# A change to a kernel

A Trainium2 kernel in raw Bass. Each change is traced through the code before it is run; then its result is given, and at the end why.

## The inputs

From the reference program:

~~~python
kernel_name = 'mk_adaln_d1_jaxref_r4_8c4886'
_drawn_inputs = setup_inputs
def setup_inputs(seed: int=0):
    np.random.seed(seed)
    _w = jnp.asarray
    def _L0_attn_setup():
        import jax, jax.numpy as jnp
        import numpy as np
        B, S, D = (4, 512, 256)
        key = jax.random.key(seed)
        k1, k2 = jax.random.split(key)
        x = jax.random.normal(k1, (B, S, D), dtype=jnp.float32)
        W = jax.random.normal(k2, (2 * D, D), dtype=jnp.float32) * 0.02
        return {'x': x, 'W': W}
    _L0_attn_in = _L0_attn_setup()
    def _L0_ffn_setup():
        import jax, jax.numpy as jnp
        import numpy as np
        H = 256
        I = 128
        E = 32
        TOP_K = 6
        N_GROUP = 8
        TOPK_GROUP = 4
        SCALE = 2.5
        N_SHARED = 2
        SI = I * N_SHARED
        B, S = (2, 256)
        key = jax.random.key(seed)
        ks = jax.random.split(key, 8)
        x = jax.random.normal(ks[0], (B, S, H), jnp.float32)
        gate_weight = jax.random.normal(ks[1], (E, H), jnp.float32) * 0.02
        e_score_correction_bias = jax.random.normal(ks[2], (E,), jnp.float32) * 0.01
        experts_gate_up = jax.random.normal(ks[3], (E, 2 * I, H), jnp.float32) * 0.02
        experts_down = jax.random.normal(ks[4], (E, H, I), jnp.float32) * 0.02
        shared_gate_w = jax.random.normal(ks[5], (SI, H), jnp.float32) * 0.02
        shared_up_w = jax.random.normal(ks[6], (SI, H), jnp.float32) * 0.02
        shared_down_w = jax.random.normal(ks[7], (H, SI), jnp.float32) * 0.02
        return {'x': x, 'gate_weight': gate_weight, 'e_score_correction_bias': e_score_correction_bias, 'experts_gate_up': experts_gate_up, 'experts_down': experts_down, 'shared_gate_w': shared_gate_w, 'shared_up_w': shared_up_w, 'shared_down_w': shared_down_w}
    _L0_ffn_in = _L0_ffn_setup()
    _L0_c = _w((lambda *s: np.random.randn(*s).astype(np.float32) * 0.05)(8, 256))
    _L0_wmod = _w((lambda *s: np.random.randn(*s).astype(np.float32) * 0.05)(256, 6 * 256) * 256 ** (-0.5))
    _d = {'L0_attn_x': _L0_attn_in['x'], 'L0_attn_W': _L0_attn_in['W'], 'L0_ffn_gate_weight': _L0_ffn_in['gate_weight'], 'L0_ffn_e_score_correction_bias': _L0_ffn_in['e_score_correction_bias'], 'L0_ffn_experts_gate_up': _L0_ffn_in['experts_gate_up'], 'L0_ffn_experts_down': _L0_ffn_in['experts_down'], 'L0_ffn_shared_gate_w': _L0_ffn_in['shared_gate_w'], 'L0_ffn_shared_up_w': _L0_ffn_in['shared_up_w'], 'L0_ffn_shared_down_w': _L0_ffn_in['shared_down_w'], 'L0_c': _L0_c, 'L0_wmod': _L0_wmod}
    _x0 = _d['L0_attn_x']
    _d['L0_attn_x'] = jax.random.normal(jax.random.fold_in(jax.random.key(seed), 1), (8, 512, 256), dtype=_x0.dtype)
    del _x0
    return _d
def setup_inputs(seed=0):
    import zlib
    import numpy as np
    out = dict(_drawn_inputs(seed))
    spreads = {}
    factors = {'L0_ffn_gate_weight': 8.0,
     'L0_ffn_e_score_correction_bias': 8.0,
     'L0_ffn_experts_gate_up': 8.0,
     'L0_ffn_experts_down': 8.0,
     'L0_ffn_shared_gate_w': 8.0,
     'L0_ffn_shared_up_w': 8.0,
     'L0_ffn_shared_down_w': 8.0}
    for name, (base, spread) in spreads.items():
        noise = np.random.default_rng([zlib.crc32(name.encode()), seed]).standard_normal(out[name].shape)
        drawn = base * np.exp(spread * noise) if base else spread * noise
        out[name] = jnp.asarray(drawn.astype(out[name].dtype))
    for name, factor in factors.items():
        out[name] = (out[name] * factor).astype(out[name].dtype)
    return out
~~~

## The kernel

This version passes the check below. Parts that the changes do not touch are left out, as marked.

~~~python
from contextlib import ExitStack
import concourse.bass as bass
from concourse import mybir
P = 128
ALU = mybir.AluOpType
ACT = mybir.ActivationFunctionType
AX = mybir.AxisListType
F32 = mybir.dt.float32
BF16 = mybir.dt.bfloat16
I32 = mybir.dt.int32
U32 = mybir.dt.uint32
LN_EPS = 1e-5
MIN_GATE = 0.25
MASKED = -1e30
N_GROUP, TOPK_GROUP, TOP_K, ROUTE_SCALE = 8, 4, 6, 2.5
SA, CA, GA, SB, CB, GB = range(6)
RSQRT_SEED = 0x5F3759DF
NEWTON = 3
XG = 8
YT = 8
def build_adaln_block(nc, x, wT, gateT, bias, guT, dnT, sguT, sdnT, cT, wmod, out):
    B, S, D = x.shape
    E = gateT.shape[1]
    I = dnT.shape[1]
    SI = sdnT.shape[0]
    KD = D // P
    KI = SI // P
    NT = S // P
    T = B * S
    NM = 6 * D
    EG = E // N_GROUP
    CAP = T + P
    ROWS = E * CAP + P
    ROW = D + 3 * TOP_K
    BLOCKS = T * TOP_K // P + E
    NH = -(-BLOCKS // P)
    with ExitStack() as ctx:
        def sb(name, shape, dt=F32):
            return ctx.enter_context(nc.sbuf_tensor(name, shape, dt))
        def sem(name):
            return ctx.enter_context(nc.semaphore(name))
# ... lines 42 to 50 left out
        earlier = sb("earlier", [P, P], BF16)
        ones_bf = sb("ones_bf", [P, P], BF16)
        upto = sb("upto", [E, E])
        before = sb("before", [P, N_GROUP, N_GROUP])
# ... lines 55 to 61 left out
        def early(free, parts=P):
            view = dn_s[:].rearrange("p e d -> p (e d)")[0:parts, taken[0]:taken[0] + free]
            taken[0] += free
            return view
        wT_s = early(KD * 2 * D).rearrange("p (k n) -> p k n", k=KD)
        mod = early(NM, B)
        sign = early(2 * D, B).rearrange("p (j d) -> p j d", j=2)
        u = [early(D) for t in range(NT)]
        t1 = early(D)
# ... lines 71 to 75 left out
        cT_s = sb("cT_s", [P, KD, B])
        silu_c = sb("silu_c", [P, KD, B])
        sig_c = sb("sig_c", [P, KD, B])
        bc = [sb(f"bc{p}", [P, 5, D]) for p in (0, 1)]
# ... lines 80 to 87 left out
        KT = sb("KT", [P, KD, S])
        V = sb("V", [P, NT, D])
# ... lines 90 to 117 left out
        cum = sb("cum", [P, E])
        cum_ex = sb("cum_ex", [P, E])
        hit = sb("hit", [P, E])
        e_f = sb("e_f", [P, NH])
        skipped = sb("skipped", [P, NH])
        valid = sb("valid", [P, NH])
        r1 = sb("r1", [P, NH])
        r2 = sb("r2", [P, NH])
        table_f = sb("table_f", [P, NH])
        table_e = sb("table_e", [P, NH], I32)
        table_r = sb("table_r", [P, NH], I32)
        base_i = sb("base_i", [P, E], I32)
        expert_row = bc[0][0:1, 0, 0:NH * P].bitcast(I32)
        start_row = bc[0][0:1, 1, 0:NH * P].bitcast(I32)
        expert_bc = bc[0][:, 2, 0:NH * P]
        xg = [rows[n // NT][:, n % NT, :] for n in range(XG)]
        yb = [h[n // NT][:, n % NT, :] for n in range(XG)]
        xgT = [V[:, n, :] for n in (0, 1)]
        sg = [h2T[:, 0, P * n:P * (n + 1)] for n in (0, 1)]
        hs = [h2T[:, 0, P * (n + 2):P * (n + 3)] for n in (0, 1)]
        hsT = [h2T[:, 1, P * n:P * (n + 1)] for n in (0, 1)]
        found = sb("found", [P, XG, 2])
        match = sb("match", [P, 2, 2, TOP_K])
        dest = [sb(f"place{n}", [P, 1], I32) for n in range(XG)]
        wmod_s = gu_s[:, 0, 0:KD * NM // (2 * I), :].rearrange("p a n -> p (a n)").rearrange(
            "p (k n) -> p k n", k=KD)
        mod_dram = nc.dram_tensor("mod_dram", [B, NM], F32)
        sorted_dram = nc.dram_tensor("sorted_dram", [ROWS, ROW], F32)
        y_dram = nc.dram_tensor("y_dram", [T * TOP_K, D], F32)
        expert_dram = nc.dram_tensor("expert_dram", [NH * P], I32)
        start_dram = nc.dram_tensor("start_dram", [NH * P], I32)
        expert_f_dram = nc.dram_tensor("expert_f_dram", [NH * P], F32)
        bank = [ctx.enter_context(nc.psum_tensor(f"bank{i}", [P, 512], F32)) for i in range(8)]
        w_loaded = sem("w_loaded")
        experts_loaded = sem("experts_loaded")
        down_loaded = sem("down_loaded")
        c_loaded = sem("c_loaded")
        wmod_first = sem("wmod_first")
        wmod_rest = sem("wmod_rest")
        x_loaded = [sem("x_loaded0"), sem("x_loaded1")]
        x_rest_loaded = sem("x_rest_loaded")
        mod_first_ready = sem("mod_first_ready")
        bc_first = [sem("bc_first0"), sem("bc_first1")]
        mod_stored = sem("mod_stored")
        bc_loaded = [sem("bc_loaded0"), sem("bc_loaded1")]
        gb_loaded = sem("gb_loaded")
        pool_const = sem("pool_const")
        consts_ready = sem("consts_ready")
        exp_c_ready = sem("exp_c_ready")
        silu_c_steps = sem("silu_c_steps")
        mod_mm = sem("mod_mm")
        mod_steps = sem("mod_steps")
        mod_ready = sem("mod_ready")
        sums_ahead = sem("sums_ahead")
        stat_steps = sem("stat_steps")
        attend_steps = sem("attend_steps")
        choose_steps = sem("choose_steps")
        place_steps = sem("place_steps")
        rank_steps = sem("rank_steps")
        share_steps = sem("share_steps")
        front_scaled = sem("front_scaled")
        norm2_scaled = sem("norm2_scaled")
        front_normal = sem("front_normal")
        norm2_normal = sem("norm2_normal")
        h_ready = sem("h_ready")
        h_turned = sem("h_turned")
        hT_ready = sem("hT_ready")
# ... lines 185 to 243 left out
        def apart(eng):
            eng.sem_inc(waits_apart, 1)
        def run_batches(eng, front, attention):
            front(0, 0, 0)
            attention(0, 0, 0, False, True)
            attention(1, 0, 1, True, True)
            with eng.Fori(1, B // 2 - 1) as m:
                attention(2 * m, m, 0, True, True)
                attention(2 * m + 1, m, 1, True, True)
            attention(B - 2, B // 2 - 1, 0, True, True)
            attention(B - 1, B // 2 - 1, 1, True, False)
        def attended_in(i):
            return bank[7 if i < NT - 1 else 5]
        def turned_in(i):
            return bank[6 if i < NT - 1 else 4]
        def first_slot(b):
            return 0 if isinstance(b, int) and b == 0 else NT
        def chain(eng, steps, base):
            done = [0]
            def link(ins):
                done[0] += 1
                ins.then_inc(steps, 1)
                eng.wait_ge(steps, base + done[0])
            link.done = done
            return link
        def run_blocks(eng, stages, skew, begin_turn=None):
            deep = max(skew)
            def one(r, q, k):
                for stage, s in zip(stages, skew):
                    if isinstance(r, int) and not 0 <= r - s < BLOCKS:
                        continue
                    stage(r - s, q + (k - s) // XG, (k - s) % XG, k - s)
# ... lines 276 to 287 left out
        def tile_of(buf, b, i):
            return buf[:, bass.ds(NT * b + i, 1), :].rearrange("p a d -> p (a d)")
# ... lines 290 to 294 left out
        def run_tiles(eng, stages):
            with eng.Fori(0, B * NT // YT) as m:
                for k in range(YT + len(stages) - 1):
                    for s, stage in enumerate(stages):
                        if 0 <= k - s < YT:
                            stage(YT * m + k - s, m, k - s)
        def load_outputs(eng, n, k):
            src = y_dram[bass.ds(n * (P * TOP_K), P * TOP_K), :].rearrange("(p j) d -> p (j d)", j=TOP_K)
            eng.dma_start(yt[k], src).then_inc(y_loaded[k], 16)
        def store_tile(eng, n):
            eng.dma_start(out.rearrange("b s d -> (b s) d")[bass.ds(n * P, P), :], tile_of(xs, 0, n)
                          ).then_inc(out_stored, 16)
        def write_pads(eng, engine, half):
            eng.wait_ge(base_ready, 1)
            with eng.Fori(0, E // 8) as q:
                _, last_rows = nc.values_load_multi_w_load_instructions(
                    base_i[0:1, bass.ds(4 * q + half * (E // 2), 4)], (engine,), min_val=0, max_val=ROWS - P)
                for row in last_rows:
                    eng.dma_start(sorted_dram[bass.ds(row, P), :], pad[:]).then_inc(padded, 16)
        block = ctx.enter_context(nc.Block())
        @block.sync
        def _(sp):
            pieces = lambda a: a.rearrange("(k p) n -> p k n", p=P)
            sp.dma_start(cT_s[:], pieces(cT)).then_inc(c_loaded, 16)
            sp.dma_start(wmod_s[:, :, 0:2 * D], pieces(wmod)[:, :, 0:2 * D]).then_inc(wmod_first, 16)
            for b in range(2):
                sp.dma_start(xs[:, NT * b:NT * (b + 1), :],
                             x[b].rearrange("(t p) d -> p t d", p=P)).then_inc(x_loaded[b], 16)
            sp.dma_start(wT_s, pieces(wT)).then_inc(w_loaded, 16)
            sp.dma_start(wmod_s[:, :, 2 * D:], pieces(wmod)[:, :, 2 * D:]).then_inc(wmod_rest, 16)
            sp.dma_start(gateT_s[:], pieces(gateT)).then_inc(w_loaded, 16)
            sp.dma_start(bias_s[:, 0, :], bias.partition_broadcast(P)).then_inc(w_loaded, 16)
            sp.wait_ge(mod_first_ready, 1)
            sp.dma_start(mod_dram[:, 0:2 * D], mod[:, 0:2 * D]).then_inc(mod_stored, 16)
            sp.wait_ge(mod_stored, 16)
            for b in range(2):
                sp.dma_start(bc[b][:, 0:2, :].rearrange("p a d -> p (a d)"),
                             mod_dram[b, 0:2 * D].partition_broadcast(P)).then_inc(bc_first[b], 16)
            sp.wait_ge(mod_ready, 1)
            sp.dma_start(mod_dram[:, 2 * D:], mod[:, 2 * D:]).then_inc(mod_stored, 16)
            sp.wait_ge(mod_stored, 16 * 2)
            for b in range(2):
                sp.dma_start(bc[b][:, 2:, :].rearrange("p a d -> p (a d)"),
                             mod_dram[b, 2 * D:GB * D].partition_broadcast(P)).then_inc(bc_loaded[b], 16)
            for b in range(2, B):
                sp.dma_start(xs[:, NT * b:NT * (b + 1), :],
                             x[b].rearrange("(t p) d -> p t d", p=P)).then_inc(x_rest_loaded, 16)
            sp.dma_start(gb_all[:], mod_dram[:, GB * D:].partition_broadcast(P)).then_inc(gb_loaded, 16)
            sp.dma_start(sgu_s[:], sguT.rearrange("(k p) n -> p k n", p=P)).then_inc(experts_loaded, 16)
            sp.dma_start(sdn_s[:], sdnT.rearrange("(k p) n -> p k n", p=P)).then_inc(experts_loaded, 16)
# ... lines 345 to 364 left out
            def first_rows_of_turn(q):
                _, regs = nc.values_load_multi_w_load_instructions(
                    start_row[0:1, bass.ds(q * XG, XG)], (mybir.EngineType.SP,), min_val=0, max_val=ROWS - P)
                first_row.update(enumerate(regs))
            def load_rows(i, q, n, at):
                if not (isinstance(i, int) and i < XG):
                    sp.wait_ge(xg_turned, i - XG + 1)
                    apart(sp)
                    sp.wait_ge(dest_ready, i - XG + 1)
                    apart(sp)
                sp.dma_start(xg[n], sorted_dram[bass.ds(first_row[at], P), :]).then_inc(xg_loaded[n], 16)
# ... lines 376 to 387 left out
        def _(pool):
# ... lines 389 to 402 left out
            g.affine_select(out=ident[:], in_=ident[:], compare_op=ALU.not_equal, fill=1.0, base=0,
                            pattern=[[-1, P]], channel_multiplier=1)
            g.affine_select(out=causal[:], in_=causal[:], compare_op=ALU.is_ge, fill=MASKED, base=0,
                            pattern=[[-1, P]], channel_multiplier=1)
            g.affine_select(out=before[:], in_=before[:], compare_op=ALU.is_gt, fill=0.0, base=0,
                            pattern=[[1, N_GROUP], [-1, N_GROUP]], channel_multiplier=0)
            g.affine_select(out=earlier[:], in_=earlier[:], compare_op=ALU.is_gt, fill=0.0, base=0,
                            pattern=[[1, P]], channel_multiplier=-1)
            g.affine_select(out=upto[:], in_=upto[:], compare_op=ALU.is_ge, fill=0.0, base=0,
                            pattern=[[1, E]], channel_multiplier=-1).then_inc(pool_const, 1)
            pool.wait_ge(pool_const, 2)
            g.tensor_copy(base[:], area[:])
            g.tensor_copy(ident_bf[:], ident[:]).then_inc(consts_ready, 1)
            def front(b, m, p):
                for t in range(NT):
                    pool.wait_ge(front_normal, NT * b + t + 1)
                    apart(pool)
                    g.tensor_tensor(h[p][:, t, :], u[t], bc[p][:, SA, :], ALU.add).then_inc(h_ready, 1)
            def scatter(b, p, tiles):
                pool.wait_ge(pos_ready, b + 1)
                apart(pool)
                for t in tiles:
                    for j in range(TOP_K):
                        g.indirect_dma_start(
                            out=sorted_dram[:, :], out_offset=bass.IndirectOffsetOnAxis(
                                ap=pos[p][:, t, j:j + 1].bitcast(U32), axis=0),
                            in_=rows[p][:, t, :], in_offset=None).then_inc(scattered[p], 16)
            def attention(b, m, p, late, more):
                if more:
                    front(b + 1, None, 1 - p)
                if not (isinstance(b, int) and b < 2):
                    scatter(b - 2, p, LATER)
                    pool.wait_ge(scattered[p], 16 * NT * TOP_K * m)
                    apart(pool)
                for t in range(NT):
                    pool.wait_ge(norm2_normal, NT * b + t + 1)
                    apart(pool)
                    g.tensor_tensor(rows[p][:, t, 0:D], u[t], bc[p][:, SB, :], ALU.add).then_inc(h2_ready, 1)
                if late:
                    scatter(b - 1, 1 - p, SOONER)
            SOONER, LATER = range(NT - 1), range(NT - 1, NT)
            run_batches(pool, front, attention)
            scatter(B - 2, B % 2, LATER)
            scatter(B - 1, (B - 1) % 2, range(NT))
            def scatter_outputs(i, q, n, at):
                pool.wait_ge(dest_ready, i + 1)
                apart(pool)
                pool.wait_ge(y_ready, i + 1)
                apart(pool)
                g.indirect_dma_start(
                    out=y_dram[:, :], out_offset=bass.IndirectOffsetOnAxis(ap=dest[n][:, 0:1].bitcast(U32), axis=0),
                    in_=yb[n], in_offset=None, bounds_check=T * TOP_K - 1, oob_is_err=False
                    ).then_inc(y_scattered[n], 16)
            run_blocks(pool, [scatter_outputs], [0])
            def third(n, m, k):
                pool.wait_ge(added, n + 1)
                apart(pool)
                g.tensor_tensor(y1[k], y1[k], y3[k][:, 2 * D:3 * D], ALU.add).then_inc(summed, 1)
            def gate(n, m, k):
                pool.wait_ge(summed, n + 1)
                apart(pool)
                g.tensor_tensor(yg[k], y1[k], tile_of(gb_all, 0, YT // NT * m + k // NT), ALU.mult
                                ).then_inc(gated, 1)
            def add_x(n, m, k):
                pool.wait_ge(gated, n + 1)
                apart(pool)
                g.tensor_tensor(tile_of(xs, 0, n), tile_of(xs, 0, n), yg[k], ALU.add).then_inc(out_ready, 1)
            run_tiles(pool, [third, gate, add_x])
        @block.tensor
        def _(pe):
            mm = nc.tensor.matmul
            pe.wait_ge(silu_c_steps, 3)
            for c in range(NM // 512):
                if c < 2:
                    pe.wait_ge([wmod_first, wmod_rest][c], 16)
                for k in range(KD):
                    last = mm(bank[c][0:B, :], silu_c[:, k, :], wmod_s[:, k, 512 * c:512 * (c + 1)],
                              start=(k == 0), stop=(k == KD - 1))
                last.then_inc(mod_mm, 1)
            pe.wait_ge(w_loaded, 16 * 3)
            pe.wait_ge(consts_ready, 1)
            def front(b, m, p):
                pe.wait_ge(h_ready, NT * b + NT)
                if not (isinstance(b, int) and b < 2):
                    pe.wait_ge(share_added, b - 1)
                for k in range(KD):
                    for t in range(NT):
                        last = nc.tensor.transpose(bank[k][:, P * t:P * (t + 1)], h[p][:, t, P * k:P * (k + 1)],
                                                   ident[:])
                    last.then_inc(h_turned, 1)
                pe.wait_ge(hT_ready, KD * b + KD)
                if not (isinstance(b, int) and b < 2):
                    pe.wait_ge(rank_read, b - 1)
                for c in range(KD):
                    for k in range(KD):
                        last = mm(bank[2 + c][:], wT_s[:, k, P * c:P * (c + 1)], hT[:, k, :],
                                  start=(k == 0), stop=(k == KD - 1))
                    last.then_inc(kt_mm, 1)
                for t in range(NT):
                    if t % 2 == 0:
                        pe.wait_ge(KT_ready, KD * b + t // 2 + 1)
                    for k in range(KD):
                        last = mm(bank[2 + t // 2][:, D * (t % 2):D * (t % 2 + 1)], hT[:, k, P * t:P * (t + 1)],
                                  wT_s[:, k, D:2 * D], start=(k == 0), stop=(k == KD - 1))
                    if t % 2 == 1:
                        last.then_inc(v_mm, 1)
            def share(b, c):
                if c == 0:
                    pe.wait_ge(V_ready, 2 * (b + 1) + 2 if not (isinstance(b, int) and b == B - 1) else 2 * B)
                else:
                    pe.wait_ge(share_hidden, KI * b + c)
                for n in range(2):
                    for k in range(KD):
                        last = mm(bank[2 + n][:], sgu_s[:, k, SI * n + P * c:SI * n + P * (c + 1)], h2T[:, k, :],
                                  start=(k == 0), stop=(k == KD - 1))
                last.then_inc(share_mm, 1)
            def share_out(b):
                pe.wait_ge(share_hidden, KI * b + KI)
                for t in range(NT):
                    for c in range(KI):
                        last = mm(bank[t // 2][:, D * (t % 2):D * (t % 2 + 1)], sh[:, c, P * t:P * (t + 1)],
                                  sdn_s[:, c, :], start=(c == 0), stop=(c == KI - 1))
                last.then_inc(share_down, 1)
            def rank_of(b):
                pe.wait_ge(share_hidden, KI * b + KI)
                pe.wait_ge(sel_ready, b + 1)
                flat = sel[:].rearrange("p t e -> p (t e)")
                mm(bank[2][:, 0:NT * E], earlier[:], flat, start=True, stop=False, skip_group_check=True)
                for t in range(1, NT):
                    mm(bank[2][:, E * t:E * NT], ones_bf[:], flat[:, 0:E * (NT - t)], start=False, stop=(t == NT - 1),
                       skip_group_check=True)
                for t in range(NT):
                    last = mm(bank[3][:, 0:E], ones_bf[:], sel[:, t, :], start=(t == 0), stop=(t == NT - 1))
                last.then_inc(rank_mm, 1)
            def score(b, i):
                keys = P * (i + 1)
                for k in range(KD):
                    mm(bank[4 + i % 2][:, 0:keys], hT[:, k, P * i:P * (i + 1)], KT[:, k, 0:keys],
                       start=(k == 0), stop=False)
                mm(bank[4 + i % 2][:, P * i:keys], ident_bf[:], causal[:], start=False, stop=True
                   ).then_inc(scored, 1)
            def attention(b, m, p, late, more):
                def turn(i):
                    pe.wait_ge(probs_ready, NT * b + i + 1)
                    for j in range(i + 1):
                        last = nc.tensor.transpose(turned_in(i)[:, P * j:P * (j + 1)], probs[i % 2][:, P * j:P * (j + 1)],
                                                   ident[:])
                    last.then_inc(probs_turned, 1)
                def attend(i):
                    pe.wait_ge(pT_ready, NT * b + i + 1)
                    if i == 0:
                        pe.wait_ge(V_ready, 2 * b + 2)
                    elif i < NT - 1:
                        pe.wait_ge(o_scaled, NT * b + i)
                    for j in range(i + 1):
                        last = mm(attended_in(i)[:, 0:D], pT_s[i % 2][:, P * j:P * (j + 1)], V[:, j, :], start=(j == 0),
                                  stop=(j == i))
                    last.then_inc(attended, 1)
# ... lines 561 to 563 left out
                if late:
                    if isinstance(b, int) and b == 1 or not isinstance(b, int) or b:
                        pe.wait_ge(experts_loaded, 16 * (2 + KD))
                    share(b - 1, 0)
# ... lines 568 to 582 left out
                if more:
                    front(b + 1, None, 1 - p)
                    score(b + 1, 0)
                    pe.wait_ge(o_scaled, NT * (b + 1))
                    score(b + 1, 1)
                pe.wait_ge(h2_ready, NT * b + NT)
                if late and not more:
                    pe.wait_ge(share_added, b)
                for k in range(KD):
# ... lines 592 to 609 left out
            pe.wait_ge(blocksT_ready, 1)
            mm(bank[5][:, 0:E], blocksT[:], upto[:], start=True, stop=True).then_inc(cum_mm, 1)
            pe.wait_ge(share_added, B)
            pe.wait_ge(table_ready, 1)
# ... lines 614 to 616 left out
            def load_expert(i, q, n, at):
                pe.reg_load(expert_reg[n], expert_row[0:1, bass.ds(i, 1)])
            def turn_rows(i, q, n, at):
                pe.wait_ge(xg_loaded[n], 16 * (q + 1))
                for k in range(KD):
                    last = nc.tensor.transpose(bank[n % 2][:, P * k:P * (k + 1)], xg[n][:, P * k:P * (k + 1)],
                                               ident[:])
                last.then_inc(xg_turned, 1)
            def up(i, q, n, at):
                e = pe.snap(expert_reg[n], min_val=0, max_val=E - 1)
                pe.wait_ge(xgT_ready, i + 1)
                for k in range(KD):
                    last = mm(bank[2 + n % 2][:, 0:2 * I], xgT[n % 2][:, P * k:P * (k + 1)],
                              gu_s[:, k, bass.ds(e, 1), :].rearrange("p a n -> p (a n)"), start=(k == 0),
                              stop=(k == KD - 1))
                last.then_inc(gu_mm, 1)
            def turn_hidden(i, q, n, at):
                pe.wait_ge(hs_ready, i + 1)
                nc.tensor.transpose(bank[4 + n % 2][:, 0:P], hs[n % 2], ident[:]).then_inc(hs_turned, 1)
            def down(i, q, n, at):
                e = pe.snap(expert_reg[n], min_val=0, max_val=E - 1)
                pe.wait_ge(hsT_ready, i + 1)
                if not (isinstance(i, int) and i < 2):
                    pe.wait_ge(y_ready, i - 1)
                mm(bank[6 + n % 2][:, 0:D], hsT[n % 2], dn_s[:, bass.ds(e, 1), :].rearrange("p a n -> p (a n)"),
                   start=True, stop=True).then_inc(y_mm, 1)
            run_blocks(pe, [turn_rows, up, load_expert, turn_hidden, down], [0, 1, 0, 2, 3])
        @block.scalar
        def _(act):
# ... lines 646 to 649 left out
            def normal(b, slot, scaled, ready):
                for t in range(NT):
                    act.wait_ge(scaled, NT * b + t + 1)
                    a(u[t], u[t], ACT.Copy, scale=rs_y[:, slot + t:slot + t + 1]).then_inc(ready, 1)
            def front(b, m, p):
                for k in range(KD):
                    act.wait_ge(h_turned, KD * b + k + 1)
                    copy(hT[:, k, :], bank[k][:]).then_inc(hT_ready, 1)
                for c in range(KD):
                    act.wait_ge(kt_mm, KD * b + c + 1)
                    copy(KT[:, c, :], bank[2 + c][:]).then_inc(KT_ready, 1)
                for c in range(2):
                    act.wait_ge(v_mm, 2 * b + c + 1)
                    copy(V[:, 2 * c:2 * c + 2, :].rearrange("p a d -> p (a d)"), bank[2 + c][:]).then_inc(V_ready, 1)
            def share(b, c):
                act.wait_ge(share_mm, KI * b + c + 1)
                a(th[:], bank[2][:], ACT.Tanh, scale=0.5).then_inc(tanh_ready, 1)
            def attention(b, m, p, late, more):
                def exps(i):
                    keys = P * (i + 1)
                    act.wait_ge(max_ready, NT * b + i + 1)
                    if i >= 2:
                        act.wait_ge(probs_turned, NT * b + i - 1)
                    a(probs[i % 2][:, 0:keys], bank[4 + i % 2][:, 0:keys], ACT.Exp, bias=negmax[:, i:i + 1],
                      accum_out=rowsum[:, i:i + 1]).then_inc(probs_ready, 1)
                def copy_turned(i):
                    act.wait_ge(probs_turned, NT * b + i + 1)
                    if i >= 2:
                        act.wait_ge(attended, NT * b + i - 1)
                    copy(pT_s[i % 2][:, 0:P * (i + 1)], turned_in(i)[:, 0:P * (i + 1)]).then_inc(pT_ready, 1)
# ... lines 680 to 693 left out
                if more:
                    front(b + 1, None, 1 - p)
                normal(b, 0, norm2_scaled, norm2_normal)
                for k in range(KD):
# ... lines 698 to 717 left out
            def copy_rows(i, q, n, at):
                act.wait_ge(xg_turned, i + 1)
                if not (isinstance(i, int) and i < 2):
                    act.wait_ge(gu_mm, i - 1)
                copy(xgT[n % 2], bank[n % 2][:, 0:D]).then_inc(xgT_ready, 1)
            def silu(i, q, n, at):
                act.wait_ge(gu_mm, i + 1)
                if not (isinstance(i, int) and i < 2):
                    act.wait_ge(hs_ready, i - 1)
                a(sg[n % 2], bank[2 + n % 2][:, 0:I], ACT.Silu).then_inc(silu_ready, 1)
            def copy_hidden(i, q, n, at):
                act.wait_ge(hs_turned, i + 1)
                if not (isinstance(i, int) and i < 2):
                    act.wait_ge(y_mm, i - 1)
                copy(hsT[n % 2], bank[4 + n % 2][:, 0:P]).then_inc(hsT_ready, 1)
            run_blocks(act, [copy_rows, silu, copy_hidden], [0, 1, 2])
            def store(n, m, k):
                act.wait_ge(out_ready, n + 1)
                apart(act)
                store_tile(act, n)
            run_tiles(act, [store])
        @block.vector
        def _(dve):
            v = nc.vector
            dve.wait_ge(exp_c_ready, 1)
            link = chain(dve, silu_c_steps, 0)
            link(v.tensor_scalar(sig_c[:], sig_c[:], 1.0, None, ALU.add))
            link(v.reciprocal(sig_c[:], sig_c[:]))
            v.tensor_tensor(silu_c[:], sig_c[:], cT_s[:], ALU.mult).then_inc(silu_c_steps, 1)
            dve.wait_ge(consts_ready, 1)
            STAT_STEPS = 5 + 3 * NEWTON
            def statistics(k, elements):
                n = NT * len(elements)
                link = chain(dve, stat_steps, STAT_STEPS * k)
                for t in range(NT):
                    last = v.bn_stats(st[:, t, :], tile_of(xs, elements[0], t))
                link(last)
                apart(dve)
                if len(elements) > 1:
                    dve.wait_ge(sums_ahead, k + 1)
                    apart(dve)
                for t in range(n):
                    last = v.bn_aggr(mv[:, t, :], st[:, t, :])
                link(last)
                y, var = rs_y[:, 0:n], rs_v[:, 0:n]
                link(v.tensor_scalar(var, mv[:, 0:n, 1], LN_EPS, None, ALU.add))
                link(v.tensor_scalar(rs_i[:, 0:n], var.bitcast(I32), 1, None, ALU.logical_shift_right))
                link(v.tensor_scalar(y.bitcast(I32), rs_i[:, 0:n], -1.0, float(RSQRT_SEED), ALU.mult, ALU.add))
                for step in range(NEWTON):
                    link(v.tensor_tensor(rs_a[:, 0:n], y, y, ALU.mult))
                    link(v.scalar_tensor_tensor(out=rs_b[:, 0:n], in0=rs_a[:, 0:n], scalar=-0.5, in1=var,
                                                op0=ALU.mult, op1=ALU.mult))
                    link(v.scalar_tensor_tensor(out=y, in0=rs_b[:, 0:n], scalar=1.5, in1=y,
                                                op0=ALU.add, op1=ALU.mult))
                assert link.done[0] == STAT_STEPS, link.done
            def sum_ahead(b):
                for t in range(NT):
                    last = v.bn_stats(st[:, NT + t, :], tile_of(xs, b, t))
                last.then_inc(sums_ahead, 1)
            def scale_tiles(b, slot, scale, scaled):
                for t in range(NT):
                    v.scalar_tensor_tensor(out=u[t], in0=tile_of(xs, b, t), scalar=mv[:, slot + t, 0:1], in1=scale,
                                           op0=ALU.subtract, op1=ALU.mult).then_inc(scaled, 1)
            def front(b, m, p):
                if isinstance(b, int) and b < 2:
                    dve.wait_ge(bc_first[p], 16)
                else:
                    dve.wait_ge(bc_loaded[p], 16 * (m + 1))
                apart(dve)
                if not (isinstance(b, int) and b < 2):
                    dve.wait_ge(h2_ready, NT * (b - 1))
                elif b == 1:
                    dve.wait_ge(h_ready, NT)
                scale_tiles(b, first_slot(b), bc[p][:, CA, :], front_scaled)
            CHOOSE = 13
            def choose_groups(b):
                link = chain(dve, choose_steps, CHOOSE * b)
                dve.wait_ge(esig_ready, b + 1)
                link(v.tensor_scalar(esig[:], esig[:], 1.0, None, ALU.add))
                link(v.reciprocal(scores[:], esig[:]))
                link(v.tensor_tensor(sfc[:], scores[:], bias_s[:].to_broadcast([P, NT, E]), ALU.add))
                link(v.tensor_reduce(gs[:], sfc[:].rearrange("p t (g e) -> p t g e", e=EG), AX.X, ALU.max))
                for t in range(NT):
                    other = gs[:, t, :].rearrange("p (a g) -> p a g", a=1).to_broadcast([P, N_GROUP, N_GROUP])
                    this = gs[:, t, :].rearrange("p (g a) -> p g a", a=1).to_broadcast([P, N_GROUP, N_GROUP])
                    v.tensor_tensor(cgt[:, t], other, this, ALU.is_gt)
                    last = v.tensor_tensor(ceq[:, t], other, this, ALU.is_equal)
                link(last)
                for t in range(NT):
                    last = v.tensor_tensor(ceq[:, t], ceq[:, t], before[:], ALU.mult)
                link(last)
                link(v.tensor_tensor(cgt, cgt, ceq, ALU.add))
                link(v.tensor_reduce(rank[:], cgt, AX.X, ALU.add))
                link(v.tensor_scalar(rank[:], rank[:], float(TOPK_GROUP), None, ALU.is_lt))
                for t in range(NT):
                    last = v.tensor_tensor(masked[:, t, :].rearrange("p (g e) -> p g e", e=EG),
                                           sfc[:, t, :].rearrange("p (g e) -> p g e", e=EG),
                                           rank[:, t, :].rearrange("p (g a) -> p g a", a=1).to_broadcast([P, N_GROUP, EG]),
                                           ALU.mult)
                link(last)
                return link
            def choose_experts(b, p, link):
                apart(dve)
                for t in range(NT):
                    last = v.max(m8[:, t, :], masked[:, t, :])
                link(last)
                apart(dve)
                for t in range(NT):
# ... lines 826 to 840 left out
            PLACE = 6
            def read_ranks(b):
                dve.wait_ge(rank_mm, b + 1)
                for t in range(NT):
                    last = v.tensor_tensor(sfc[:, t, :], bank[2][:, E * t:E * (t + 1)], base[:], ALU.add)
                last.then_inc(rank_steps, 1)
                dve.wait_ge(rank_steps, b + 1)
                v.tensor_tensor(base[:], base[:], bank[3][:, 0:E], ALU.add).then_inc(rank_read, 1)
            def place(b, p):
                link = chain(dve, place_steps, PLACE * b)
                def of_each(table, out):
                    for t in range(NT):
                        last = v.tensor_tensor(pr[:, t], eq[:, t], table[:, t, :].rearrange("p (a e) -> p a e", a=1)
                                               .to_broadcast([P, TOP_K, E]), ALU.mult)
                    link(last)
                    with nc.allow_low_precision(reason="whole numbers, at most one of them not 0"):
                        return v.tensor_reduce(out, pr[:], AX.X, ALU.add)
                link(of_each(scores, raw[:]))
                link(v.tensor_reduce(tsum[:], raw[:], AX.X, ALU.add))
                link(v.tensor_scalar(tsum[:], tsum[:], 1e-20, None, ALU.add))
                link(v.reciprocal(tsum[:], tsum[:]))
                for t in range(NT):
                    v.tensor_scalar(rows[p][:, t, D + 2 * TOP_K:ROW], raw[:, t, :], tsum[:, t:t + 1], ROUTE_SCALE,
                                    ALU.mult, ALU.mult)
                v.tensor_scalar(dest0[:], dest0[:], float(S * TOP_K), None, ALU.add)
                of_each(sfc, pos[p][:]).then_inc(pos_ready, 1)
                assert link.done[0] == PLACE, link.done
            def share(b, c):
                dve.wait_ge(tanh_ready, KI * b + c + 1)
                v.scalar_tensor_tensor(out=th[:], in0=th[:], scalar=1.0, in1=bank[2][:], op0=ALU.add, op1=ALU.mult
                                       ).then_inc(share_steps, 1)
                dve.wait_ge(share_steps, (KI + 1) * b + c + 1)
                v.scalar_tensor_tensor(out=sh[:, c, :], in0=th[:], scalar=0.5, in1=bank[3][:], op0=ALU.mult,
                                       op1=ALU.mult).then_inc(share_hidden, 1)
            def add_share(b):
                dve.wait_ge(share_down, b + 1)
                gb = tile_of(gb_all, 0, b).rearrange("p (a d) -> p a d", a=1).to_broadcast([P, 2, D])
                halves = [sh[:, c, :].rearrange("p (a d) -> p a d", a=2) for c in range(NT // 2)]
                for c in range(NT // 2):
                    last = v.tensor_tensor(halves[c], bank[c][:].rearrange("p (a d) -> p a d", a=2), gb, ALU.mult)
                last.then_inc(share_steps, 1)
                dve.wait_ge(share_steps, (KI + 1) * (b + 1))
                for c in range(NT // 2):
                    two = xs[:, bass.ds(NT * b + 2 * c, 2), :]
                    last = v.tensor_tensor(two, two, halves[c], ALU.add)
                last.then_inc(share_added, 1)
            def attention(b, m, p, late, more):
                def row_max(b, i):
                    dve.wait_ge(scored, NT * b + i + 1)
                    v.tensor_reduce(negmax[:, i:i + 1], bank[4 + i % 2][:, 0:P * (i + 1)], AX.X, ALU.max, negate=True
                                    ).then_inc(max_ready, 1)
                steps = chain(dve, attend_steps, 2 * NT * b)
                def output(i):
                    dve.wait_ge(attended, NT * b + i + 1)
                    steps(v.reciprocal(rinv[:, i:i + 1], rowsum[:, i:i + 1]))
                    v.scalar_tensor_tensor(out=t1, in0=attended_in(i)[:, 0:D], scalar=rinv[:, i:i + 1], in1=h[p][:, i, :],
                                           op0=ALU.mult, op1=ALU.add).then_inc(o_scaled, 1)
                    dve.wait_ge(o_scaled, NT * b + i + 1)
                    steps(v.tensor_tensor(t2[i % 2], t1, bc[p][:, GA, :], ALU.mult))
                    v.tensor_tensor(tile_of(xs, b, i), tile_of(xs, b, i), t2[i % 2], ALU.add).then_inc(x2_ready, 1)
                if not (isinstance(b, int) and (b == 0 or b >= B - 2)):
                    sum_ahead(b + 2)
                if late:
# ... lines 904 to 909 left out
                row_max(b, 2)
                if isinstance(b, int) and b == 0:
                    for q in (0, 1):
                        dve.wait_ge(bc_loaded[q], 16)
                        apart(dve)
                output(0)
                if late:
                    share(b - 1, 1)
                row_max(b, 3)
                output(1)
                if more:
                    front(b + 1, m + 1 if p == 1 else m, 1 - p)
                if late:
                    read_ranks(b - 1)
                if late:
                    add_share(b - 1)
                output(2)
                output(3)
                if isinstance(b, int) and b == 0:
                    dve.wait_ge(gb_loaded, 16)
                    apart(dve)
                    dve.wait_ge(x_rest_loaded, 16 * (B - 2))
                    apart(dve)
                    sum_ahead(2)
                dve.wait_ge(x2_ready, NT * b + NT)
                apart(dve)
                dve.wait_ge(h_ready, NT * (b + 2) if more else NT * B)
                apart(dve)
                statistics(b + 1, [b] if isinstance(b, int) and b >= B - 2 else [b, b + 2])
                scale_tiles(b, 0, bc[p][:, CB, :], norm2_scaled)
                if more:
                    row_max(b + 1, 0)
                    row_max(b + 1, 1)
                if late:
                    place(b - 1, 1 - p)
            dve.wait_ge(mod_mm, 1)
            v.tensor_copy(mod[:, 0:D], bank[0][0:B, 0:D])
            v.tensor_scalar(mod[:, D:2 * D], bank[0][0:B, D:2 * D], 1.0, None, ALU.add).then_inc(mod_first_ready, 1)
            for q in (0, 1):
                dve.wait_ge(x_loaded[q], 16)
                apart(dve)
            sum_ahead(1)
            statistics(0, [0, 1])
            dve.wait_ge(mod_mm, NM // 512)
            v.tensor_copy(mod[:, D * GA:D * (SB + 1)], bank[1][0:B, :])
            v.tensor_scalar(mod[:, D * CB:D * GB], bank[2][0:B, 0:D], 1.0, None, ALU.add)
            v.tensor_copy(mod[:, D * GB:D * (GB + 1)], bank[2][0:B, D:2 * D]).then_inc(mod_steps, 1)
            dve.wait_ge(mod_steps, 1)
            gates = [(sign[:, j, :], mod[:, D * n:D * (n + 1)]) for j, n in enumerate((GA, GB))]
            for twice, gate in gates:
                last = v.tensor_scalar(twice, gate, 0.0, 2.0, ALU.is_ge, ALU.mult)
            last.then_inc(mod_steps, 1)
            dve.wait_ge(mod_steps, 2)
            for twice, gate in gates:
                last = v.scalar_tensor_tensor(out=gate, in0=twice, scalar=1.0, in1=gate, op0=ALU.subtract, op1=ALU.mult)
            last.then_inc(mod_steps, 1)
            dve.wait_ge(mod_steps, 3)
            for twice, gate in gates:
                last = v.tensor_scalar(gate, gate, MIN_GATE, None, ALU.max)
            last.then_inc(mod_steps, 1)
            dve.wait_ge(mod_steps, 4)
            for twice, gate in gates:
                last = v.scalar_tensor_tensor(out=gate, in0=twice, scalar=1.0, in1=gate, op0=ALU.subtract, op1=ALU.mult)
            last.then_inc(mod_ready, 1)
            run_batches(dve, front, attention)
            link = choose_groups(B - 1)
            share(B - 1, 0)
            choose_experts(B - 1, (B - 1) % 2, link)
            share(B - 1, 1)
            read_ranks(B - 1)
            place(B - 1, (B - 1) % 2)
            link = chain(dve, table_steps, 0)
            dve.wait_ge(rank_read, B)
            v.tensor_copy(base_i[:], base[:]).then_inc(base_ready, 1)
            link(v.tensor_tensor(cum[:], base[:], area[:], ALU.subtract))
            link(v.tensor_scalar(blocks_i[:], cum[:], float(P - 1), None, ALU.add))
            link(v.tensor_scalar(blocks_i[:], blocks_i[:], P.bit_length() - 1, None, ALU.logical_shift_right))
            v.tensor_copy(blocks_f[:], blocks_i[:]).then_inc(blocks_ready, 1)
            dve.wait_ge(blocks_turned, 1)
            v.tensor_copy(blocksT[:], bank[4][0:E, 0:P]).then_inc(blocksT_ready, 1)
            dve.wait_ge(cum_mm, 1)
            link(v.tensor_copy(cum[:], bank[5][:, 0:E]))
            link(v.tensor_tensor(cum_ex[:], cum[:], blocks_f[:], ALU.subtract))
            for n in range(NH):
                link(v.tensor_scalar(hit[:], cum[:], block_no[:, n:n + 1], None, ALU.is_le))
                link(v.tensor_reduce(e_f[:, n:n + 1], hit[:], AX.X, ALU.add))
                link(v.scalar_tensor_tensor(out=hit[:], in0=experts_iota[:], scalar=e_f[:, n:n + 1], in1=cum_ex[:],
                                            op0=ALU.is_equal, op1=ALU.mult))
                link(v.tensor_reduce(skipped[:, n:n + 1], hit[:], AX.X, ALU.add))
            v.tensor_scalar(table_e[:], e_f[:], float(E - 1), None, ALU.min)
            v.tensor_scalar(table_f[:], e_f[:], float(E - 1), None, ALU.min)
            link(v.tensor_scalar(valid[:], e_f[:], float(E), float(P), ALU.is_lt, ALU.mult))
            link(v.tensor_tensor(r1[:], block_no[:], skipped[:], ALU.subtract))
            link(v.tensor_tensor(r2[:], r1[:], valid[:], ALU.mult))
            v.scalar_tensor_tensor(out=table_r[:], in0=e_f[:], scalar=float(CAP), in1=r2[:], op0=ALU.mult, op1=ALU.add
                                   ).then_inc(table_ready, 1)
            add_share(B - 1)
            dve.wait_ge(table_loaded, 16 * 3)
            def find_dest(i, q, n, at):
                dve.wait_ge(xg_loaded[n], 16 * (q + 1))
                apart(dve)
                v.scalar_tensor_tensor(out=match[:, n % 2],
                                       in0=xg[n][:, D:D + TOP_K].rearrange("p (a j) -> p a j", a=1)
                                       .to_broadcast([P, 2, TOP_K]), scalar=expert_bc[:, bass.ds(i, 1)],
                                       in1=xg[n][:, D + TOP_K:ROW].rearrange("p (a j) -> p a j", a=2),
                                       op0=ALU.is_equal, op1=ALU.mult).then_inc(dest_steps, 1)
                dve.wait_ge(dest_steps, 2 * i + 1)
                v.tensor_reduce(found[:, n, :], match[:, n % 2], AX.X, ALU.add).then_inc(dest_steps, 1)
                dve.wait_ge(dest_steps, 2 * i + 2)
                if not (isinstance(i, int) and i < XG):
                    dve.wait_ge(y_scattered[n], 16 * q)
                v.tensor_scalar(dest[n][:], found[:, n, 0:1], -1.0, None, ALU.add).then_inc(dest_ready, 1)
            def hidden(i, q, n, at):
                dve.wait_ge(silu_ready, i + 1)
                if not (isinstance(i, int) and i < 2):
                    dve.wait_ge(hs_turned, i - 1)
                v.tensor_tensor(hs[n % 2], sg[n % 2], bank[2 + n % 2][:, I:2 * I], ALU.mult).then_inc(hs_ready, 1)
            def copy_out(i, q, n, at):
                dve.wait_ge(y_mm, i + 1)
                v.tensor_scalar(yb[n], bank[6 + n % 2][:, 0:D], found[:, n, 1:2], None, ALU.mult
                                ).then_inc(y_ready, 1)
            run_blocks(dve, [find_dest, hidden, copy_out], [1, 1, 3])
            def halve(n, m, k):
                dve.wait_ge(y_loaded[k], 16 * (m + 1))
                v.tensor_tensor(y3[k], yt[k][:, 0:3 * D], yt[k][:, 3 * D:6 * D], ALU.add).then_inc(halved, 1)
            def two_of_three(n, m, k):
                dve.wait_ge(halved, n + 1)
                v.tensor_tensor(y1[k], y3[k][:, 0:D], y3[k][:, D:2 * D], ALU.add).then_inc(added, 1)
            run_tiles(dve, [halve, two_of_three])
def kernel(**inputs):
# ... lines 1040 to 1054 left out
    args = [nc.dram_tensor(k, a.shape, mb.dt.from_np(a.dtype), kind="ExternalInput").ap() for k, a in arrays.items()]
    out = nc.dram_tensor("out", f["L0_attn_x"].shape, mb.dt.float32, kind="ExternalOutput").ap()
# ... lines 1057 to 1060 left out
~~~

## The check

Each version is built for the chip and then run in the instruction-level simulator with its race detector on. The run must end, and the outputs must be finite and agree with the reference within bounds. A version can fail by a data race, a semaphore race, a deadlock, NaN or inf, wrong values, a read of memory that it has not written, or a refusal by the build. The simulator fills memory that was never written with NaN and refuses most reads of bytes that still belong to an earlier tile.

## Change 1, to the kernel above

~~~diff
--- before.py
+++ after.py
@@ -778,6 +778,28 @@
                 for t in range(NT):
                     v.scalar_tensor_tensor(out=u[t], in0=tile_of(xs, b, t), scalar=mv[:, slot + t, 0:1], in1=scale,
                                            op0=ALU.subtract, op1=ALU.mult).then_inc(scaled, 1)
+            def rest_of_modulation():
+                dve.wait_ge(mod_mm, NM // 512)
+                v.tensor_copy(mod[:, D * GA:D * (SB + 1)], bank[1][0:B, :])
+                v.tensor_scalar(mod[:, D * CB:D * GB], bank[2][0:B, 0:D], 1.0, None, ALU.add)
+                v.tensor_copy(mod[:, D * GB:D * (GB + 1)], bank[2][0:B, D:2 * D]).then_inc(mod_steps, 1)
+                dve.wait_ge(mod_steps, 1)
+                gates = [(sign[:, j, :], mod[:, D * n:D * (n + 1)]) for j, n in enumerate((GA, GB))]
+                for twice, gate in gates:
+                    last = v.tensor_scalar(twice, gate, 0.0, 2.0, ALU.is_ge, ALU.mult)
+                last.then_inc(mod_steps, 1)
+                dve.wait_ge(mod_steps, 2)
+                for twice, gate in gates:
+                    last = v.scalar_tensor_tensor(out=gate, in0=twice, scalar=1.0, in1=gate, op0=ALU.subtract, op1=ALU.mult)
+                last.then_inc(mod_steps, 1)
+                dve.wait_ge(mod_steps, 3)
+                for twice, gate in gates:
+                    last = v.tensor_scalar(gate, gate, MIN_GATE, None, ALU.max)
+                last.then_inc(mod_steps, 1)
+                dve.wait_ge(mod_steps, 4)
+                for twice, gate in gates:
+                    last = v.scalar_tensor_tensor(out=gate, in0=twice, scalar=1.0, in1=gate, op0=ALU.subtract, op1=ALU.mult)
+                last.then_inc(mod_ready, 1)
             def front(b, m, p):
                 if isinstance(b, int) and b < 2:
                     dve.wait_ge(bc_first[p], 16)
@@ -789,6 +811,8 @@
                 elif b == 1:
                     dve.wait_ge(h_ready, NT)
                 scale_tiles(b, first_slot(b), bc[p][:, CA, :], front_scaled)
+                if isinstance(b, int) and b == 0:
+                    rest_of_modulation()
             CHOOSE = 13
             def choose_groups(b):
                 link = chain(dve, choose_steps, CHOOSE * b)
@@ -950,27 +974,6 @@
                 apart(dve)
             sum_ahead(1)
             statistics(0, [0, 1])
-            dve.wait_ge(mod_mm, NM // 512)
-            v.tensor_copy(mod[:, D * GA:D * (SB + 1)], bank[1][0:B, :])
-            v.tensor_scalar(mod[:, D * CB:D * GB], bank[2][0:B, 0:D], 1.0, None, ALU.add)
-            v.tensor_copy(mod[:, D * GB:D * (GB + 1)], bank[2][0:B, D:2 * D]).then_inc(mod_steps, 1)
-            dve.wait_ge(mod_steps, 1)
-            gates = [(sign[:, j, :], mod[:, D * n:D * (n + 1)]) for j, n in enumerate((GA, GB))]
-            for twice, gate in gates:
-                last = v.tensor_scalar(twice, gate, 0.0, 2.0, ALU.is_ge, ALU.mult)
-            last.then_inc(mod_steps, 1)
-            dve.wait_ge(mod_steps, 2)
-            for twice, gate in gates:
-                last = v.scalar_tensor_tensor(out=gate, in0=twice, scalar=1.0, in1=gate, op0=ALU.subtract, op1=ALU.mult)
-            last.then_inc(mod_steps, 1)
-            dve.wait_ge(mod_steps, 3)
-            for twice, gate in gates:
-                last = v.tensor_scalar(gate, gate, MIN_GATE, None, ALU.max)
-            last.then_inc(mod_steps, 1)
-            dve.wait_ge(mod_steps, 4)
-            for twice, gate in gates:
-                last = v.scalar_tensor_tensor(out=gate, in0=twice, scalar=1.0, in1=gate, op0=ALU.subtract, op1=ALU.mult)
-            last.then_inc(mod_ready, 1)
             run_batches(dve, front, attention)
             link = choose_groups(B - 1)
             share(B - 1, 0)
~~~

### Trace

1. The diff, in order.
 - Hunk 1 defines `rest_of_modulation()` on the vector engine. It reads `bank[1]` and `bank[2]`, writes `mod[:, D * GA:]` and `sign`, waits on `mod_mm` at 3, and increments `mod_steps` and finally `mod_ready`.
 - Hunk 2 calls it at the end of the vector engine's `front`, after `scale_tiles`, only when `b` is the int 0.
 - Hunk 3 removes the same lines from their old place, between `statistics(0, [0, 1])` and `run_batches(dve, front, attention)`. The block moves past the waits of `front(0, 0, 0)` and the four `scale_tiles` instructions.

2. Sizes. The inputs give B=8, S=512, D=256, so P=128, NT=4, KD=2 and NM=1536. `NM // 512` is 3, so the modulation matmuls fill `bank[0]`, `bank[1]` and `bank[2]`, partitions 0 to 7, 512 columns each. `mod_mm` reaches 3. The vector engine reads `bank[0]` before `mod_first_ready`, which stays in its old place. `bank[1]` and `bank[2]` are read by the moved block.

3. How often does the block run? `run_batches` calls `front(0, 0, 0)` once with an int 0. The other calls pass `b + 1`, which is 1 or more, or a register expression. The test `isinstance(b, int) and b == 0` therefore holds once. The values 1 to 4 of `mod_steps` and the 1 of `mod_ready` come out as before. The semaphore counts agree.

4. Can the vector engine's new order deadlock? `front(0)` waits for `bc_first[0]` at 16. That load waits for `mod_first_ready`, incremented earlier on the vector queue, and for `mod_stored` at 16. The sync engine issues the `wmod_rest` load before it waits on `mod_first_ready`. The PE's modulation loop needs only `silu_c_steps` at 3, `wmod_first` and `wmod_rest`. None of these needs `mod_ready`. The later waits on `bc_loaded` in `attention(0)` come after the block in vector program order, so `mod_ready` is raised first. No cycle appears.

5. Do the `mod` bytes clash with the DMA in flight? The first store reads `mod[:, 0:2 * D]`, and the block writes columns from `D * GA` = 512 up. The columns are disjoint, and the second store waits for `mod_ready`. `sign` and `u[t]` are successive cuts of the `early` counter, so the scaled tiles do not overlap `sign`. The steps inside the block keep their `mod_steps` waits between dependent instructions. The operands are unchanged: one PSUM input per instruction and SBUF outputs, so the block stays legal for this engine.

6. Who next writes `bank[1]` and `bank[2]`? The PE's `front(0, 0, 0)` runs `nc.tensor.transpose(bank[k][:, P * t:P * (t + 1)], ...)` for k = 0, 1, so it writes `bank[0]` and `bank[1]` on all 128 partitions. Then `mm(bank[2 + c][:], ...)` writes `bank[2]` and `bank[3]`. The question is which line holds those writes until the vector engine has read the modulation results.

7. The printed waits of the PE after its modulation matmuls and before the first transpose are `w_loaded` at 48, `consts_ready` at 1 and `h_ready` at `NT * 0 + NT` = 4. The next waits, on `share_added` and `rank_read`, are skipped for `b < 2`. `w_loaded` counts three loads issued before `mod_first_ready`, and `consts_ready` comes from the Pool engine. Neither depends on the moved block.

8. `h_ready` in the old order: Pool raises it after `front_normal`, which the scalar engine raises in `normal` after `front_scaled`, which the vector engine raises in `scale_tiles`. In the old kernel `scale_tiles(0, ...)` followed the whole modulation block in program order, and that block waits for its own PSUM reads through `mod_steps` at 1. So `h_ready` at 4 implied that `bank[1]` and `bank[2]` had been read. That chain was the guard.

9. `h_ready` in the new order: the vector engine issues four `scalar_tensor_tensor` with `front_scaled` increments, and only then waits on `mod_mm` and copies `bank[1]`. `front_scaled` = 4 says nothing about instructions that follow it on the vector queue. The chain to `h_ready` = 4 therefore carries no knowledge of the reads.

10. Is there a schedule on which they meet? Suppose `wmod_rest` lands late. The PE is still in its loop at c=1; meanwhile the vector, scalar and Pool engines can bring `h_ready` to 4, since that needs only `bank[0]` and the first third of `wmod`. When `mod_mm` becomes 3 the PE's `h_ready` wait is already met, and its transposes into `bank[0]` and then `bank[1]` start as the vector engine starts `v.tensor_copy(mod[:, D * GA:D * (SB + 1)], bank[1][0:B, :])`. With early weights the copy likely finishes first, but nothing enforces it.

11. Does the PE order itself by other means? `mod_mm` orders PE matmuls before the vector reads, not vector reads before later PE writes. For `bank[2]`, the PE waits on `hT_ready` at 2, raised by scalar copies of `bank[0]` and `bank[1]` after `h_turned`; that path again contains no vector instruction after `scale_tiles`. So both banks are exposed, `bank[1]` first. The Trainium skill's PSUM page says a PE write and a VectorE access on the same bank and quadrant at the same time raise a collision, so a semaphore must guard the bank. Partitions 0 to 7 lie in quadrant 0, which the transposes cover.

12. Left-out lines: the region around `run_batches` for the PE and the scalar engine's opening are not printed. The printed `front` of the PE has no wait on `mod_steps` or `mod_ready`, and `mod_ready` is otherwise used by the sync engine.

13. Weighing. Counts, SBUF ranges and progress hold. The one loss is the ordering of the vector reads of `bank[1]` and `bank[2]` before the PE's transposes and K matmuls of batch 0. The conflict is an unordered read and write of the same PSUM bytes, which the race detector should report whether or not the values come out right. The forecast is a data race on `bank[1]`, in the first batch.

Verdict before the run: it fails with a data race (chance of passing: 8 in 100).

### Result

The version failed with a data race.

~~~text
PsumBankConflict: PSUM bank conflict (core 0): PE WRITE(bank1) and the earlier DVE READ(bank1) both use PSUM bank 1, partitions 0-31, and nothing orders them: the earlier instruction is DVE instruction #38 and engine PE is only synchronized with DVE instructions through #37.
Prior Instruction I-3876 : DVE TensorCopy wait:S[mod_mm]>=3 out=[dt.float32@dn_s_set+1536:[[8192, 8], [1, 512]]] in=[dt.float32@bank1_set:[[512, 8], [1, 512]]] 
Current Instruction I-1609 :  PE Matmult out=[dt.float32@bank1_set:[[512, 128], [1, 128]]] in=[dt.float32@ident_set:[[128, 128], [1, 128]], dt.float32@h0_set+128:[[1024, 128], [1, 128]]] start_tensor_calc=True stop_tensor_calc=True is_transpose=True tile_size=(128, 128) tile_position=(0, 0) 
~~~

## Trying a fix

Step 9 found this fault, with step 11 widening it to `bank[2]`. DVE #38 is the moved `bank[1]` copy, and "through #37" is where PE's `h_ready` knowledge ends. PE needs `mod_steps` at 1 before its transposes, since that increment follows both banks' reads.

~~~diff
--- before.py
+++ after.py
@@ -482,4 +482,5 @@
             pe.wait_ge(w_loaded, 16 * 3)
             pe.wait_ge(consts_ready, 1)
+            pe.wait_ge(mod_steps, 1)
             def front(b, m, p):
                 pe.wait_ge(h_ready, NT * b + NT)
~~~

The first `mod_steps` increment sits on the last `bank[2]` copy, so the wait orders all three PSUM reads before any later PE write. The moved block needs only `mod_mm` at 3, raised earlier on PE, so no cycle forms. Increments 2 to 4 follow the vector engine's own waits and do not race. The remaining risk is a left-out load that relied on the old order, which seems small. Chance of passing: 93 in 100.

The patched version passed the check.

The pass confirms that the added wait orders the vector reads before the batch-0 transposes; the patched version was not run on a chip. It cures the fault and keeps the block after `scale_tiles`. It gives up the overlap of those reads with the `bank[0]` transposes, which need no such order; a wait before the k = 1 transposes would spare them. "The moved block needs only `mod_mm` at 3" is false: its place in the queue also puts it behind `bc_first[0]` at 16, which waits on nothing later on the PE.

## Why change 1 failed

The rule comes from the Trainium skill's PSUM page: a PE write and a VectorE access of one bank and quadrant need an order. Before the change the vector engine's program order, with the `mod_steps` waits, put the reads ahead of `scale_tiles`, and so ahead of `h_ready` at 4, on which the PE waits; the change puts them behind `scale_tiles`, and `h_ready` no longer covers them. A chip can be harmed: simultaneous access raises a collision, in which the reader mostly gets wrong data, and an early transpose overwrites the modulation.

The trace in hindsight. Steps 8, 9 and 11 decided it and hold, and the message names the bank that step 13 forecast.

Step 10 is false in "needs only `bank[0]` and the first third of `wmod`": `h_ready` at 4 also needs `x_loaded[0]` and `x_loaded[1]` at 16 and `bc_first[0]` at 16. In change 1 no printed semaphore wait holds the PE's transposes back until the vector engine has read `bank[1]`.

The `bank[2]` exposure of step 11 is right by the printed lines, though the message reports `bank[1]`; the wait in the patched version covers both. Step 12 left the unprinted PE and scalar lines open; the message settles that none orders the `bank[1]` pair.

To carry over. When a block that reads PSUM is moved later on its engine, list the next writers of each bank and check whether the semaphore they wait on was raised by an instruction that the block used to precede.
